# A change to a kernel

A Trainium2 kernel in raw Bass. Each change is traced through the code before it is run; then its result is given, and at the end why.

## The inputs

From the reference program:

~~~python
kernel_name = 'mk_seq_preln_d1_jaxref_r4_531247'
_drawn_inputs = setup_inputs
def setup_inputs(seed: int=0):
    np.random.seed(seed)
    _w = jnp.asarray
    def _L0_attn_setup():
        import jax, jax.numpy as jnp
        import numpy as np
        D_MODEL = 256
        NHEAD = 16
        HEAD_DIM = D_MODEL // NHEAD
        key = jax.random.key(seed)
        ks = jax.random.split(key, 5)
        s = 1.0 / np.sqrt(D_MODEL)
        x = jax.random.normal(ks[0], (4, 512, D_MODEL), dtype=jnp.float32)
        W_qkv = jax.random.uniform(ks[1], (D_MODEL, 3 * D_MODEL), jnp.float32, -s, s)
        b_qkv = jax.random.uniform(ks[2], (3 * D_MODEL,), jnp.float32, -s, s)
        W_out = jax.random.uniform(ks[3], (D_MODEL, D_MODEL), jnp.float32, -s, s)
        b_out = jax.random.uniform(ks[4], (D_MODEL,), jnp.float32, -s, s)
        return {'x': x, 'W_qkv': W_qkv, 'b_qkv': b_qkv, 'W_out': W_out, 'b_out': b_out}
    _L0_attn_in = _L0_attn_setup()
    def _L0_ffn_setup():
        import jax, jax.numpy as jnp
        import numpy as np
        B, L, D, H, E, TOP_K = (4, 512, 256, 1024, 8, 2)
        LN_EPS = 1e-05
        key = jax.random.key(seed)
        ks = jax.random.split(key, 8)
        x = jax.random.normal(ks[0], (B, L, D), dtype=jnp.float32)
        gate_w = jax.random.normal(ks[1], (D, E), dtype=jnp.float32) / np.sqrt(D)
        w1 = jax.random.normal(ks[2], (E, D, H), dtype=jnp.float32) / np.sqrt(D)
        b1 = jnp.zeros((E, H), dtype=jnp.float32)
        w2 = jax.random.normal(ks[3], (E, H, D), dtype=jnp.float32) / np.sqrt(H)
        b2 = jnp.zeros((E, D), dtype=jnp.float32)
        gamma = jnp.ones((D,), dtype=jnp.float32)
        beta = jnp.zeros((D,), dtype=jnp.float32)
        return {'x': x, 'gate_w': gate_w, 'w1': w1, 'b1': b1, 'w2': w2, 'b2': b2, 'gamma': gamma, 'beta': beta}
    _L0_ffn_in = _L0_ffn_setup()
    _d = {'L0_attn_x': _L0_attn_in['x'], 'L0_attn_W_qkv': _L0_attn_in['W_qkv'], 'L0_attn_b_qkv': _L0_attn_in['b_qkv'], 'L0_attn_W_out': _L0_attn_in['W_out'], 'L0_attn_b_out': _L0_attn_in['b_out'], 'L0_ffn_gate_w': _L0_ffn_in['gate_w'], 'L0_ffn_w1': _L0_ffn_in['w1'], 'L0_ffn_b1': _L0_ffn_in['b1'], 'L0_ffn_w2': _L0_ffn_in['w2'], 'L0_ffn_b2': _L0_ffn_in['b2'], 'L0_ffn_gamma': _L0_ffn_in['gamma'], 'L0_ffn_beta': _L0_ffn_in['beta']}
    _x0 = _d['L0_attn_x']
    _d['L0_attn_x'] = jax.random.normal(jax.random.fold_in(jax.random.key(seed), 1), (8, 512, 256), dtype=_x0.dtype)
    del _x0
    return _d
def setup_inputs(seed=0):
    import zlib
    import numpy as np
    out = dict(_drawn_inputs(seed))
    spreads = {'L0_ffn_b1': (0.0, 0.314),
     'L0_ffn_b2': (0.0, 0.1),
     'L0_ffn_gamma': (1.0, 0.2),
     'L0_ffn_beta': (0.0, 0.1)}
    factors = {}
    for name, (base, spread) in spreads.items():
        noise = np.random.default_rng([zlib.crc32(name.encode()), seed]).standard_normal(out[name].shape)
        drawn = base * np.exp(spread * noise) if base else spread * noise
        out[name] = jnp.asarray(drawn.astype(out[name].dtype))
    for name, factor in factors.items():
        out[name] = (out[name] * factor).astype(out[name].dtype)
    return out
~~~

## The kernel

This version passes the check below. Parts that the changes do not touch are left out, as marked.

~~~python
import math
from contextlib import ExitStack
import concourse.bass as bass
import concourse.mybir as mybir
ALU = mybir.AluOpType
ACT = mybir.ActivationFunctionType
AX = mybir.AxisListType
F32 = mybir.dt.float32
F16 = mybir.dt.float16
BF16 = mybir.dt.bfloat16
I32 = mybir.dt.int32
P = 128
# ... lines 13 to 16 left out
        self.base, self.at, self.end = base, start, end
    def take(self, words, dt=F32, **dims):
        a, self.at = self.at, self.at + words
        assert self.at <= self.end, (self.at, self.end)
        v = self.base[:, a:a + words]
        if dt != F32:
            v = v.bitcast(dt)
        if dims:
            names = list(dims)
            v = v.rearrange(f"p ({' '.join(names)}) -> p {' '.join(names)}", **{k: dims[k] for k in names[1:]})
        return v
# ... lines 28 to 30 left out
    def wait_ge(self, sem, value):
        if value > self.past.get(sem, 0):
            self.past[sem] = value
            self.engine.wait_ge(sem, value)
class Steps:
    def __init__(self, sem):
        self.sem, self.count = sem, 0
    def mark(self, instruction):
        instruction.then_inc(self.sem, 1)
        self.count += 1
        return self.count
def build(nc, t):
    B, T, D = t["L0_attn_x"].shape
    E, _, F = t["L0_ffn_w1"].shape
    HD = 16
    H = D // HD
    SCALE = HD ** -0.5
    KC = D // P
# ... lines 49 to 52 left out
    HG = 4
    NG = H // HG
    UNITS = B * NG
# ... lines 56 to 61 left out
    PAIR, HALF_ROWS = 2, P // 2
    HQ = HG // PAIR
    STACK, TOPS = 3 * HD, 2
    BITS, SHIFT = 11, 13
    EW = 2 * KC * F
    HALF = EW // 4
    LATE = 2
    MIDDLE = range(2, E - LATE)
    EARLY = B
# ... lines 71 to 85 left out
    WIDTH = [P * c for c in CHUNKS]
    ctx = ExitStack()
    with ctx:
        sems = {}
        def sem(name):
            if name not in sems:
                sems[name] = ctx.enter_context(nc.semaphore(name))
            return sems[name]
        def dram(name, shape, dt):
            return nc.dram_tensor(name, shape, dt).ap()
        qk_dram = dram("qk_parts", (2, B, H, 3, HD, T), F16)
        v_dram = dram("v_rows", (B, T, H, HD), F32)
        o_dram = dram("weighed_values", (2, P, T), F32)
        inverse_dram = dram("inverse_sums", (2, HG, T), F32)
# ... lines 100 to 105 stand in the diff
        arena = ctx.enter_context(nc.sbuf_tensor("arena", [P, WORDS], F32))
        banks = ctx.enter_context(nc.psum_tensor("banks", [P, 8, 512], F32))
        keep = Area(arena, 0, 3088)
        ident = keep.take(P)
        ident_h = keep.take(P // 2, F16)
        mask_b = keep.take(P // 2, BF16)
        upper_b = keep.take(P // 2, BF16)
        ones_b = keep.take(P // 2, BF16)
        prefer = keep.take(E)
        gamma = keep.take(D)
        beta = keep.take(D)
        b_out = keep.take(D)
        w_out = keep.take(KC * D, k=KC, n=D)
        gate_w = keep.take(KC * E, k=KC, e=E)
        iota_16 = keep.take(P // 2, F16)
        token_of = keep.take(NT, I32)
        spare_row = keep.take(LOCAL, I32)
# ... lines 123 to 129 stand in the diff
        taken = keep.take(E)
        so_far = [keep.take(E) for _ in PARTS[:ALL + 1]]
        slot_token = [keep.take(n * c + LOCAL, I32) for _, n, _, c in PARTS]
        b1_now = [keep.take(FC) for _ in range(2)]
        share = keep.take(TC * E, c=TC, e=E)
        weight = [keep.take(TC) for _ in range(2)]
        weight_u = [keep.take(TC) for _ in range(2)]
        HEAD = keep.at
        S_TOP, S_SCALE, S_TMP, S_UNDO = stat[:, 0:8], stat[:, 8:12], stat[:, 16:24], stat[:, 24:28]
        UNDO_1, UNDO_2 = stat[:, 28:29], stat[:, 29:30]
        SCALE_W = [S_SCALE[:, 0:1], S_SCALE[:, 1:2]]
        SCALE_X, SCALE_H = S_SCALE[:, 2:3], S_SCALE[:, 3:4]
        Q_OWN, Q_ALL, Q_TMP, Q_SCALE, Q_UNDO = (qk_stat[:, a:a + n] for a, n in ((0, 4), (4, 4), (8, 4), (12, 2), (14, 2)))
        EXP_SCALE = qk_stat[:, 16:17]
        a2 = Area(arena, HEAD, WORDS)
        lent = Area(weights, (E - LATE) * EW, E * EW)
# ... lines 146 to 148 left out
        PT_AT, PT_LEN = (0, 640, 1024, 512), TT * (TT + 1) // 2 * P
        p_T = [area.take(HG * PT_LEN, h=HG, c=PT_LEN) for area in (lent, a2)]
        V_WIDE, V_LEN = 2 * HG * HD, TT * 2 * HG * HD
        v_one = [area.take(V_LEN) for area in (lent, a2)]
        v_blocks = [x[:, 0:TT * V_WIDE].rearrange("p (t d) -> p t d", t=TT) for x in v_one]
        LENT = -(-(HG * PT_LEN + V_LEN) // HALF)
        assert LENT == late_dram.shape[0] and LENT * HALF == 3 * EW // 2
        o_raw = a2.take(T)
        o_dense = [a2.take(T) for _ in range(KC)]
        o_inverse = [a2.take(T) for _ in range(KC)]
        sums = [a2.take(HG * TT) for _ in range(2)]
        turned = a2.take(KC * T, k=KC, t=T)
        x2 = a2.take(TT * D, t=TT, d=D)
        rows = a2.take(TT * D, t=TT, d=D)
        W_AT = a2.at
        w_parts = a2.take(EW // 4, F16, s=2, w=F)
# ... lines 165 to 170 stand in the diff
        top_T = a2.take(P // 2, F16)
        moments = a2.take(TT * 6, t=TT, s=6)
        mean_var = a2.take(TT * 2, t=TT, s=2)
        newton = [a2.take(2 * TT, n=2, t=TT) for _ in range(3)]
        shift = a2.take(2 * TT, n=2, t=TT)
        one_more = a2.take(TT)
        logit = a2.take(TT * E, t=TT, e=E)
        g1, g2 = a2.take(TT * E, t=TT, e=E), a2.take(TT * E, t=TT, e=E)
        first, second, gap, one, share_1 = (a2.take(TT) for _ in range(5))
        choice = a2.take(TT * TOPK * E, t=TT, k=TOPK, e=E)
        orders = a2.take(TT * TOPK, t=TT, k=TOPK)
        chosen = a2.take(TT * E // 2, BF16, t=TT, e=E)
        before = a2.take(TT * E, t=TT, e=E)
# ... lines 184 to 188 left out
        a1 = Area(weights, MIDDLE.start * EW, MIDDLE.stop * EW)
# ... lines 190 to 220 left out
        w_sb = weights[:, :].rearrange("p (e w) -> p e w", e=E)
        w_16 = weights[:, :].bitcast(F16).rearrange("p (e m k s w) -> p e m k s w", e=E, m=2, k=2, s=2)
        matrices = [(e_, m_) for e_ in [*range(E - LATE, E), *range(E - LATE)] for m_ in range(2)]
        pieces = [(e_, m_, k_) for e_ in range(E) for m_ in range(2) for k_ in range(2)]
        late_pieces = pieces[4 * (E - LATE):4 * (E - LATE) + LENT]
# ... lines 226 to 228 left out
        for i in range(W_SPLITS):
            s_ = 0 if i < LENT else i % 2
# ... lines 231 to 234 left out
        def parts_of(i):
            e_, m_, k_ = splits[i]
            return (w_high, w_low) if i < LENT else (w_16[:, e_, m_, k_, 0, :], w_16[:, e_, m_, k_, 1, :])
        UNIT = 48
# ... lines 239 to 246 left out
        def at(tick, stage, n):
            table_of.setdefault(tick, []).append((stage, n))
        for u in range(UNITS):
# ... lines 250 to 254 left out
            at(base + 45, "mask", (u, 2))
            if u + 1 < UNITS:
                at(base - 14, "top_split", u + 1)
                at(base + 5, "top_turn", u + 1)
                at(base + 10, "top_copy", u + 1)
                at(base + 16, "top_in", u + 1)
            if u + 3 < UNITS:
                at(base - 4, "load_unit", u + 3)
            if u + 1 < UNITS:
                at(base + 54, "load_v", u + 1)
            after = base + UNIT
            for i, kt in enumerate(W_ORDER):
                at(after + (6, 16, 24, 34)[i], "weigh", (u, kt))
            at(after + 41, "copy_o", u)
# ... lines 269 to 286 stand in the diff
            at(base - 20, "load_raw", i)
            at(base, "high_weights", i)
            at(base + 9, "low_weights", i)
            if i < LENT:
                at(base + 15, "store_weights", i)
        for i in range(LENT):
            at(UNITS * UNIT - 4, "load_late", i)
        ranked_at = {}
        for b in range(B):
            base = (b + 1) * NG * UNIT
            at(base + 142, "load_again", b)
            at(base + 186, "with_bias", b)
            base += 78 if b == B - 1 else 8
            for half in range(2):
                at(base + 175 + 12 * half, "out_proj", (b, half))
                at(base + 181 + 12 * half, "copy_out", (b, half))
                at(base + 193 + 12 * half, "add_out", (b, half))
# ... lines 304 to 329 left out
            for step in range(6):
                at(base + 461 + 3 * step, "gate_weights", (b, step))
                at(base + 478 + 3 * step, "rank", (b, step))
            at(base + 505, "shares_out", b)
            for tt in range(TT):
                at(base + 506 + 12 * tt, "place", (b, tt))
            ranked_at[b] = base + 496
        for i, (batches, _, _, _) in enumerate(PARTS):
            base = max(ranked_at[batches - 1] + 16, 7 * NG * UNIT + 88) + (168 if i > ALL else 0)
            for step in range(16):
                at(base + 3 * step, "lay_out", (i, step))
            if i <= ALL:
                at(base + (8 if i == 0 else 56), "table", i)
            for e_ in range(E + 1):
# ... lines 344 to 351 stand in the diff
            if j + 1 < TILES:
                at(base, "turn", j + 1)
                at(base + 2, "bias", j + 1)
                at(base + 3, "turn_high", j + 1)
                at(base + 5, "turn_low", j + 1)
                for c2 in range(FC // 2):
                    at(base + 21 + 5 * c2, "hidden", (j + 1, c2))
                    at(base + 26 + 5 * c2, "gelu", (j + 1, c2))
                    at(base + 29 + 5 * c2, "split_hidden", (j + 1, c2))
                at(base + 46, "weigh_b2", j + 1)
            if j >= 0:
                for p in range(FC // 2):
                    at(base + 1 + 5 * p, "expert_out", (j, p))
                at(base + 25, "make_y", j)
                if j + 2 < TILES:
                    at(base + 8, "gather", j + 2)
# ... lines 368 to 375 left out
        for stage, n in timetable:
# ... lines 377 to 434 left out
        def rows_of(vector):
            return vector.partition_broadcast(P)
# ... lines 437 to 440 left out
        def tensor(pe):
# ... lines 442 to 452 left out
            def project(b):
                w.wait_ge(sem("w_qkv_in"), 48)
                w.wait_ge(sem("xT"), 2 * b + 2)
                for half in range(2):
                    for s in range(2):
                        tt = half * 2 + s
                        for k in range(KC):
                            m = pe.matmul(banks[:, (4, 7)[half], s * D:(s + 1) * D],
# ... lines 461 to 491 left out
            def maxima_scores(u, slot, j):
                half = slice(HALF_ROWS * j, HALF_ROWS * j + STACK)
# ... lines 494 to 496 left out
                for h, qt, to in blocks:
                    pe.matmul(bank[:, to:to + (qt + 1) * P], q_st[u % 4][half, h, qt * P:qt * P + P],
                              k_st[u % 4][half, h, 0:(qt + 1) * P], start=(to == 0), stop=False, skip_group_check=True)
# ... lines 500 to 516 left out
            def scores_T(u, i, number):
                j, blocks = E_USES[i]
                half = slice(HALF_ROWS * j, HALF_ROWS * j + STACK + TOPS)
                if before_use[number] is not None:
                    w.wait_ge(*turn_free(number))
                for h, kt, to in blocks:
                    m = pe.matmul(turn_bank(number)[:, to:to + T - kt * P], k_st[u % 4][half, h, kt * P:kt * P + P],
                                  q_st[u % 4][half, h, kt * P:T], start=True, stop=True)
# ... lines 525 to 564 left out
            def out_proj(b, half):
                w.wait_ge(sem("o_divided"), KC * (b + 1))
                w.wait_ge(sem("vectors_in"), 96)
                bank = take_side("out_proj", (b, half))
                for s in range(2):
                    tt = 2 * half + s
# ... lines 571 to 609 left out
            def expert_weights(j, m_):
                return weights[:, :].bitcast(F16)[:, bass.ds(expert_of[j] * (2 * EW) + m_ * EW, EW)]
            def hidden(j, c2):
# ... lines 613 to 619 left out
                w.wait_ge(sem("late_in"), 16 * LENT)
# ... lines 621 to 681 left out
        def scalar(act):
# ... lines 683 to 688 left out
            def load_weights(e_, m_):
                act.dma_start(
                    w_sb[:, e_, m_ * EW // 2:(m_ + 1) * EW // 2].rearrange("p (c n) -> p c n", c=(KC, FC)[m_]),
                    t[("L0_ffn_w1", "L0_ffn_w2")[m_]][e_].rearrange("(c p) n -> p c n", p=P)).then_inc(
                    sem(f"w_in{m_}{e_}"), 16)
# ... lines 694 to 724 left out
                    act.activation(qk_full[number % 2], banks[:, 5 + c % 2, :], ACT.Identity, bias=b_qk[:, c:c + 1],
                                   scale=scale).then_inc(sem("qk_full"), 1)
                    if b == 0 and c == 0:
                        normalise(1)
                    if c == 1 and b + 1 < B:
                        turn(b + 1)
                    if (b, c) == (B - 1, 2):
                        w.wait_ge(sem("first_top"), 1)
                        copy_tops(banks[:, O_BANK, :]).then_inc(sem("first_top_copied"), 1)
            def copy_tops(bank):
                return act.copy(top_T[0:TOPS * HG * TT, :], bank.bitcast(F16)[0:TOPS * HG * TT, 0:P])
            def exponentials(u, i):
                for s in range(2):
# ... lines 738 to 744 stand in the diff
                    h, kt, _ = blocks[0]
                    if kt == 2:
                        act.activation(p_T[u % 2][:, j:HG:PAIR, 2 * T:PT_LEN], bank.rearrange("p (h c) -> p h c", h=2),
                                       ACT.Exp, scale=EXP_SCALE).then_inc(sem("exped"), 1)
                    else:
                        act.activation(p_T[u % 2][:, PAIR * h + j, PT_AT[kt]:PT_AT[kt] + T], bank, ACT.Exp,
                                       scale=EXP_SCALE).then_inc(sem("exped"), 1)
            def top_copy(u):
                w.wait_ge(sem("side_made"), side_made("top_turn", u))
                w.wait_ge(sem("top_in"), 16 * PAIR * TOPS * u)
                copy_tops(side_bank("top_turn", u)).then_inc(sem("act_freed"), 1)
            def copy_o(u):
                w.wait_ge(sem("weighed"), TT * (u + 1))
# ... lines 758 to 783 left out
            def copy_out(b, half):
                w.wait_ge(sem("side_made"), side_made("out_proj", (b, half)))
                if b > 0:
                    w.wait_ge(sem("side_made"), side_made("gate", b - 1))
                act.copy(turned[:, half, :], side_bank("out_proj", (b, half))).then_inc(sem("act_freed"), 1)
# ... lines 789 to 799 left out
            def high_weights(i):
                w.wait_ge(sem("scales"), 1)
                w.wait_ge(sem(f"raw_in{raw_buffer[i]}"), 16 * raw_count[i])
                if 0 < i < LENT:
                    w.wait_ge(sem("w_stored"), 32 * i)
                act.activation(parts_of(i)[0], w_raw[raw_buffer[i]], ACT.Copy, scale=SCALE_W[splits[i][1]]).then_inc(
                    sem("w_high"), 1)
            def load_late(i, e_, m_, k_):
                w.wait_ge(sem("weighed"), TT * (UNITS - 1))
                w.wait_ge(sem("w_stored"), 32 * LENT)
                act.dma_start(w_16[:, e_, m_, k_, :, :], late_dram[i]).then_inc(sem("late_in"), 16)
# ... lines 811 to 829 left out
            def weigh_b2(j):
# ... lines 831 to 836 left out
                for c in range(CHUNKS[j]):
                    m = act.activation(weighed_b2[j % 2][:, c, :], b2_all[:, bass.ds(expert * D, D)], ACT.Copy,
# ... lines 839 to 889 left out
        def vector(v):
# ... lines 891 to 934 left out
            def qk_scales():
                w.wait_ge(sem("w_qkv_in"), 48)
                for i in range(2):
                    v.tensor_reduce(Q_OWN[:, i:i + 1], w_qkv[:, :, i * D:(i + 1) * D], AX.XY, ALU.max,
                                    apply_absolute_value=True)
                    m = v.tensor_reduce(Q_OWN[:, 2 + i:3 + i], b_qk[:, KC * i:KC * (i + 1)], AX.X, ALU.max,
                                        apply_absolute_value=True)
# ... lines 942 to 963 left out
            def project(b, following):
                for half in range(2):
                    w.wait_ge(sem("v_made"), 2 * b + half + 1)
                    if b > 0:
                        w.wait_ge(sem("v_store"), 16 * b)
                    v.tensor_tensor(
                        v_out[:, 2 * half:2 * half + 2, :].rearrange("p s (g d h) -> p s g h d", g=NG, h=HG),
                        banks[:, (4, 7)[half], :].rearrange("p (s g h d) -> p s g h d", s=2, g=NG, h=HG),
                        b_v.rearrange("p (g h d) -> p g h d", g=NG, h=HG).unsqueeze(1).broadcast_to(
                            [P, 2, NG, HG, HD]), ALU.add).then_inc(sem("v_added"), 1)
                for c in range(2 * KC):
                    number = 2 * KC * b + c
                    for _ in range(8):
                        next(following, None)
                    if b >= OPEN:
                        for slot in opening[c]:
                            maxima(b - OPEN, slot)
# ... lines 981 to 1001 stand in the diff
                m = own.mark(v.scalar_tensor_tensor(S_TOP[:, 3:4], S_TOP[:, 2:3], float(D), S_TOP[:, 0:1],
                                                    ALU.mult, ALU.mult))
                w.wait_ge(own.sem, m)
                m = own.mark(both(S_TOP[:, 3:4], S_TOP[:, 3:4], S_TOP[:, 4:5], ALU.add))
                w.wait_ge(own.sem, m)
                m = own.mark(v.tensor_scalar(S_TMP[:, 0:4].bitcast(I32), S_TOP[:, 0:4].bitcast(I32), 23, None,
                                             ALU.logical_shift_right))
                w.wait_ge(own.sem, m)
                m = own.mark(v.tensor_scalar(S_TMP[:, 0:4].bitcast(I32), S_TMP[:, 0:4].bitcast(I32), 80.0, 200.0,
                                             ALU.max, ALU.min))
                w.wait_ge(own.sem, m)
                own.mark(v.tensor_scalar(S_TMP[:, 4:8].bitcast(I32), S_TMP[:, 0:4].bitcast(I32), -1.0,
                                         float(127 * 2 + 14), ALU.mult, ALU.add))
                m = own.mark(v.tensor_scalar(S_TMP[:, 0:4].bitcast(I32), S_TMP[:, 0:4].bitcast(I32), -14.0, None, ALU.add))
                w.wait_ge(own.sem, m)
                own.mark(v.tensor_scalar(S_SCALE.bitcast(I32), S_TMP[:, 4:8].bitcast(I32), 23, None, ALU.logical_shift_left))
                m = own.mark(v.tensor_scalar(S_UNDO.bitcast(I32), S_TMP[:, 0:4].bitcast(I32), 23, None,
# ... lines 1019 to 1022 left out
            def maxima(u, slot):
# ... lines 1024 to 1027 left out
                if slot == 4:
                    m = v.tensor_reduce(out[:, :, :, 1], pair.rearrange("p j (h k) -> p j h k", h=2), AX.X, ALU.max,
                                        negate=True)
                elif slot % 2 == 0:
                    m = v.tensor_reduce(out[:, :, slot // 2, 3], pair, AX.X, ALU.max, negate=True)
                else:
                    v.tensor_reduce(out[:, :, slot // 2, 2], pair[:, :, 0:3 * P], AX.X, ALU.max, negate=True)
                    m = v.tensor_reduce(out[:, :, slot // 2, 0], pair[:, :, 3 * P:T], AX.X, ALU.max, negate=True)
                m.then_inc(sem("maxed"), 1)
            def invert(u):
# ... lines 1038 to 1041 left out
            def add_out(b, half):
                w.wait_ge(sem("with_bias"), b + 1)
                w.wait_ge(*side_out("out_proj", (b, half)))
                own_x = x2[:, 2 * half:2 * half + 2, :]
                v.tensor_tensor(own_x, turned[:, half, :].rearrange("p (s d) -> p s d", s=2), own_x,
# ... lines 1047 to 1077 left out
            def choose(b, step):
# ... lines 1079 to 1084 left out
                if part == 0:
                    i = v.tensor_reduce(top_, src, AX.X, ALU.max)
# ... lines 1087 to 1090 left out
                elif part == 3:
                    i = v.tensor_reduce(order, g1, AX.X, ALU.max)
# ... lines 1093 to 1127 left out
            def rank_of(b, step):
# ... lines 1129 to 1150 left out
                elif step == 2:
                    i = v.tensor_reduce(rank, by_choice, AX.X, ALU.add)
# ... lines 1153 to 1164 left out
            def low_weights(i):
                w.wait_ge(sem("w_high"), i + 1)
                if 0 < i < LENT:
                    w.wait_ge(sem("w_stored"), 32 * i)
                high, low = parts_of(i)
                v.scalar_tensor_tensor(low, w_raw[raw_buffer[i]], SCALE_W[splits[i][1]], high, ALU.mult,
                                       ALU.subtract).then_inc(sem("w_low"), 1)
            laid_at = [0]
            def lay_out(i, step):
# ... lines 1174 to 1201 left out
                elif step in (5, 6, 7, 8):
# ... lines 1203 to 1206 left out
                    elif step == 6:
                        m = own.mark(v.tensor_reduce(odd[:, 0:1], odd, AX.X, ALU.add))
# ... lines 1209 to 1227 left out
                elif step == 13:
                    own.mark(v.tensor_tensor(taken, taken, newly, ALU.add))
                    m = own.mark(v.tensor_reduce(own_tiles, ended[:, 0:n, :], AX.X, ALU.add))
# ... lines 1231 to 1237 left out
            def lay_slots(i, e_):
                if e_ == E and i < ALL:
# ... lines 1240 to 1242 left out
                to = v.value_load(first_chunk[0:1, e_:e_ + 1], min_val=0, max_val=PARTS[i][1] * PARTS[i][3])
                if e_ == E:
                    v.tensor_copy(slot_token[i][:, bass.ds(to, LOCAL)], spare_row).then_inc(sem("laid_out"), 1)
                    return
                rows_from = table[:, e_, 0:LOCAL]
                if i > 0:
                    start = v.value_load(source_chunk[0:1, e_:e_ + 1], min_val=0, max_val=LOCAL)
                    rows_from = table[:, e_, bass.ds(start, LOCAL)]
                m = v.tensor_copy(slot_token[i][:, bass.ds(to, LOCAL)], rows_from)
                if e_ < E - 1 or i >= ALL:
# ... lines 1253 to 1255 left out
            def stage_bias(j):
# ... lines 1257 to 1260 left out
                v.tensor_copy(b1_now[j % 2], b1_sb.rearrange("p e c -> p (e c)")[:, bass.ds(which * FC, FC)]).then_inc(
                    sem("staged"), 1)
            def turn_low(j):
# ... lines 1264 to 1279 left out
                v.tensor_reduce(weight[s][:, 0:n], share[:, 0:n, :], AX.X, ALU.add).then_inc(sem("weight"), 1)
# ... lines 1281 to 1300 left out
                    w.wait_ge(sem("added"), 16 * CHUNKS_TO[j - 1])
                for c in range(CHUNKS[j]):
                    m = v.scalar_tensor_tensor(y[s][:, c, :], banks[:, 6, c * D:(c + 1) * D],
                                               weight_u[s][:, c:c + 1], weighed_b2[s][:, c, :], ALU.mult, ALU.add)
                m.then_inc(sem("y_made"), 1)
            numbers()
            for _ in know_rows(0):
                pass
            qk_scales()
            for _ in know_rows(1):
                pass
            qk_scales_2()
            v.memset(rows[:, :, :], 0.0).then_inc(sem("rows_zero"), 1)
            for b in range(B):
# ... lines 1315 to 1324 stand in the diff
                if stage == "combo":
                    later, slot = divmod(M_SLOTS * n[0] + n[1] + AHEAD, M_SLOTS)
                    if later < UNITS:
                        maxima(later, slot)
# ... lines 1329 to 1335 stand in the diff
                    find_scales_2()
                elif stage == "low_weights":
                    low_weights(n)
                elif stage == "add_out":
                    add_out(*n)
                elif stage == "moments":
                    moments_of(*n)
                elif stage == "variance":
                    variance(n)
                elif stage == "rsqrt":
                    rsqrt(*n)
                elif stage == "shifts":
                    shifts(n)
                elif stage == "gamma" and n >= B - 2:
# ... lines 1350 to 1373 left out
        def gpsimd(g):
# ... lines 1375 to 1383 left out
                            channel_multiplier=1)
            g.affine_select(out=ident_h, in_=ident_h, compare_op=ALU.not_equal, fill=1.0, base=0, pattern=[[-1, P]],
                            channel_multiplier=1)
            g.affine_select(out=mask_b, in_=mask_b, compare_op=ALU.is_ge, fill=NEG, base=0, pattern=[[-1, P]],
                            channel_multiplier=1)
            g.affine_select(out=upper_b, in_=upper_b, compare_op=ALU.is_gt, fill=0.0, base=0, pattern=[[1, P]],
                            channel_multiplier=-1)
            g.iota(b_out[:, 0:P].bitcast(I32), [[1, P]], base=0, channel_multiplier=0)
            g.iota(b_out[:, P:P + E].bitcast(I32), [[-1, E]], base=E, channel_multiplier=0)
            g.iota(spare_row, [[0, LOCAL]], base=N, channel_multiplier=1)
            g.iota(token_of, [[P, NT]], base=0, channel_multiplier=1).then_inc(sem("consts"), 1)
            w.wait_ge(sem("qk_own"), 1)
            g.partition_all_reduce(Q_ALL, Q_OWN, P, bass.bass_isa.ReduceOp.max).then_inc(sem("qk_all"), 1)
            g.memset(v_blocks[1][:, :, HG * HD:V_WIDE], 1.0)
# ... lines 1398 to 1404 stand in the diff
                if u > 1:
                    w.wait_ge(sem("side_made"), side_made("top_turn", u - 1))
                elif u == 1:
                    w.wait_ge(sem("first_top"), 1)
                m = own.mark(g.tensor_scalar(top_small, top[u % 2], 2.0 ** -SHIFT, None, ALU.mult))
                w.wait_ge(own.sem, m)
                m = own.mark(g.tensor_copy(top_part[:, 0], top_small))
                w.wait_ge(own.sem, m)
                g.tensor_tensor(top_part[:, 1], top_small, top_part[:, 0], ALU.subtract).then_inc(sem("top_split"), 1)
            def divide(b, k):
                for half in range(2):
                    w.wait_ge(sem(f"inverse_moved{half}"), 16 * (KC * b + k + 1))
                    w.wait_ge(sem(f"o_moved{half}"), 32 * (KC * b + k + 1))
                g.tensor_tensor(o_inverse[k], o_dense[k], o_inverse[k], ALU.mult).then_inc(sem("o_divided"), 1)
            def place(b, tt):
# ... lines 1420 to 1424 left out
                for k in range(TOPK):
                    g.indirect_dma_start(
                        slots_dram[:, :], bass.IndirectOffsetOnAxis(slot_index[b % 2][:, tt, k:k + 1], 0),
# ... lines 1428 to 1441 left out
            def gather(j):
# ... lines 1443 to 1451 left out
                for c in range(CHUNKS[j]):
                    g.indirect_dma_start(
                        gathered[j % 3][:, c, :], None, rows_dram[:, :],
                        bass.IndirectOffsetOnAxis(slot_of(j, c), 0)).then_inc(sem(f"gathered{j % 3}"), 16)
# ... lines 1456 to 1459 left out
            def scatter(j):
                w.wait_ge(sem("y_made"), j + 1)
                w.wait_ge(sem("acc_out"), 16 * PARTS[PART_OF[j]][0])
                for c in range(CHUNKS[j]):
                    if j > 0 and (c == 0 or PART_OF[j] >= ALL):
                        w.wait_ge(sem("added"), 16 * (CHUNKS_TO[j] + c))
                    g.indirect_dma_start(
                        acc_dram[:, :], bass.IndirectOffsetOnAxis(slot_of(j, c), 0),
                        y[j % 2][:, c, :], None, compute_op=ALU.add).then_inc(sem("added"), 16)
            top_split(0)
            for stage, n in timetable:
                if stage == "mask":
                    mask(*n)
                elif stage == "top_split":
                    top_split(n)
                elif stage == "divide":
# ... lines 1476 to 1485 stand in the diff
                    g.tensor_tensor(x2, x2, over_tiles(b_out), ALU.add).then_inc(sem("with_bias"), 1)
                elif stage == "gamma" and n < B - 2:
                    w.wait_ge(sem("rows_scaled"), n + 1)
                    m = own.mark(g.tensor_tensor(rows, rows, over_tiles(gamma), ALU.mult))
                elif stage == "beta" and n < B - 2:
                    w.wait_ge(own.sem, m)
                    g.tensor_tensor(rows, rows, over_tiles(beta), ALU.add).then_inc(
                        sem("beta_added"), 1)
                elif stage == "gather":
                    gather(n)
                elif stage == "scatter":
                    scatter(n)
        def sync(sp):
            w = Once(sp)
            sp.dma_start(w_qkv, t["L0_attn_W_qkv"].rearrange("(k p) n -> p k n", p=P)).then_inc(sem("w_qkv_in"), 16)
            bias = t["L0_attn_b_qkv"]
            sp.dma_start(b_qk, bias[0:2 * D].rearrange("(c p) -> p c", p=P), allow_slow_non_contiguous=True).then_inc(
                sem("w_qkv_in"), 16)
            sp.dma_start(b_v, rows_of(bias[2 * D:3 * D])).then_inc(sem("w_qkv_in"), 16)
            w.wait_ge(sem("numbers"), 1)
            sp.dma_start(gamma, rows_of(t["L0_ffn_gamma"])).then_inc(sem("vectors_in"), 16)
            sp.dma_start(beta, rows_of(t["L0_ffn_beta"])).then_inc(sem("vectors_in"), 16)
            sp.dma_start(b_out, rows_of(t["L0_attn_b_out"])).then_inc(sem("vectors_in"), 16)
            sp.dma_start(w_out, t["L0_attn_W_out"].rearrange("(k p) n -> p k n", p=P)).then_inc(sem("vectors_in"), 16)
            sp.dma_start(gate_w, t["L0_ffn_gate_w"].rearrange("(k p) e -> p k e", p=P)).then_inc(sem("vectors_in"), 16)
            sp.dma_start(b1_sb, t["L0_ffn_b1"].rearrange("e (c p) -> p e c", p=P),
                         allow_slow_non_contiguous=True).then_inc(sem("vectors_in"), 16)
            sp.dma_start(slots_dram.rearrange("(e p c) o -> p e (c o)", e=E, p=P),
                         spare_row.unsqueeze(1).broadcast_to([P, E, LOCAL])).then_inc(sem("spare_slots"), 16)
            w.wait_ge(sem("rows_zero"), 1)
            sp.dma_start(rows_dram[N:N + P, 0:D], rows[:, 0, :]).then_inc(sem("spare_rows"), 16)
            sp.dma_start(rows_dram[N:N + P, D:ROW], rows[:, 1, 0:E]).then_inc(sem("spare_rows"), 16)
            for b in range(PARTS[0][0], B):
                sp.dma_start(rows_dram[b * T:(b + 1) * T, 0:D].rearrange("(t p) d -> p t d", p=P), rows).then_inc(
                    sem("spare_rows"), 16)
                sp.dma_start(rows_dram[b * T:(b + 1) * T, D:ROW].rearrange("(t p) e -> p t e", p=P),
                             rows[:, :, 0:E]).then_inc(sem("spare_rows"), 16)
            w.wait_ge(sem("spare_rows"), 32 * (B - PARTS[0][0] + 1))
            sp.dma_start(acc_dram[N:N + P, :], rows[:, 0, :]).then_inc(sem("spare_acc"), 16)
            def load_unit(u):
                b, g = divmod(u, NG)
                s = u % 4
                if u >= 4:
                    w.wait_ge(sem("scored_T"), BANKS_A_UNIT * (u - 3))
                w.wait_ge(sem("memory_set"), 1)
                w.wait_ge(*qk_stored(g // 2, b))
                w.wait_ge(*qk_stored(KC + g // 2, b))
                for j in range(PAIR):
                    here = slice(HALF_ROWS * j, HALF_ROWS * j + STACK)
                    for stack, which in ((q_st[s], 0), (k_st[s], 1)):
                        sp.dma_start(stack[here, :, :],
                                     qk_dram[which, b, g * HG + j:(g + 1) * HG:PAIR].rearrange("h s d t -> (s d) h t")
                                     ).then_inc(sem(f"qk_in{s}"), 16)
            def load_v(u):
                b, g = divmod(u, NG)
# ... lines 1541 to 1547 stand in the diff
            def keep_o(u):
                w.wait_ge(sem("o_copied"), u + 1)
                if u >= 2:
                    w.wait_ge(sem(f"o_moved{u % 2}"), 32 * (u // 2))
                sp.dma_start(o_dram[u % 2], o_raw).then_inc(sem("o_kept"), 16)
            def move_o(u):
                b, g = divmod(u, NG)
                k, half = divmod(g, 2)
                if b > 0:
                    w.wait_ge(sem("o_divided"), KC * (b - 1) + k + 1)
                w.wait_ge(sem("o_kept"), 16 * (u + 1))
                if u >= 2:
                    w.wait_ge(sem(f"inverse_kept{u % 2}"), 16 * (u // 2))
                heads = o_dram[u % 2].rearrange("(h s) t -> h s t", h=HG)
                sp.dma_start(o_dense[k][HG * HD * half:HG * HD * (half + 1), :], heads[:, 0:HD, :]).then_inc(
                    sem(f"o_moved{u % 2}"), 16)
                sp.dma_start(sums[u % 2], heads[:, HD, :].rearrange("h (a c) -> h a c", c=HG * TT)).then_inc(
                    sem(f"o_moved{u % 2}"), 16)
            def keep_inverse(u):
# ... lines 1567 to 1569 left out
                sp.dma_start(inverse_dram[u % 2].rearrange("h (a c) -> (h a) c", c=HG * TT), sums[u % 2]).then_inc(
                    sem(f"inverse_kept{u % 2}"), 16)
            def move_inverse(u):
                b, g = divmod(u, NG)
                k, half = divmod(g, 2)
# ... lines 1575 to 1577 left out
                sp.dma_start(o_inverse[k][HG * HD * half:HG * HD * (half + 1), :],
                             inverse_dram[u % 2].unsqueeze(1).broadcast_to([HG, HD, T])).then_inc(
                    sem(f"inverse_moved{u % 2}"), 16)
            def load_raw(i, e_, m_, k_):
                if raw_before[i] is not None:
                    w.wait_ge(sem("w_low"), raw_before[i] + 1)
                elif i > 0:
                    w.wait_ge(sem("w_stored"), 32 * LENT)
                n = (KC, FC)[m_]
                sp.dma_start(
                    w_raw[raw_buffer[i]].rearrange("p (c n) -> p c n", c=n // 2),
                    t[("L0_ffn_w1", "L0_ffn_w2")[m_]][e_].rearrange("(c p) n -> p c n", p=P)[
                        :, k_ * (n // 2):(k_ + 1) * (n // 2), :]).then_inc(sem(f"raw_in{raw_buffer[i]}"), 16)
            def store_weights(i):
                w.wait_ge(sem("w_low"), i + 1)
                for s_, part in enumerate(parts_of(i)):
                    sp.dma_start(late_dram[i, :, s_, :], part).then_inc(sem("w_stored"), 16)
            def load_again(b):
                if b > 0:
                    w.wait_ge(sem("acc_out"), 16 * b)
                sp.dma_start(x2, t["L0_attn_x"][b].rearrange("(t p) d -> p t d", p=P)).then_inc(sem("x_again"), 16)
            def load_table(i):
                batches = PARTS[i][0]
                for half in range(2):
                    w.wait_ge(sem(f"placed{half}"), 16 * TT * TOPK * ((batches + 1 - half) // 2))
# ... lines 1603 to 1605 left out
                sp.dma_start(table[:, :, 0:LOCAL], slots_dram.rearrange("(e p c) o -> p e (c o)", e=E, p=P)).then_inc(
                    sem("table_in"), 16)
            def top_in(u):
# ... lines 1609 to 1613 left out
                for s in range(TOPS):
                    for j in range(PAIR):
                        row, first_row = HALF_ROWS * j + STACK + s, (PAIR * s + j) * HQ * TT
                        sp.dma_start(q_st[u % 4][row:row + 1, :, :].rearrange("o h (t c) -> o (h t) c", c=P),
                                     top_T[first_row:first_row + HQ * TT, :]).then_inc(sem("top_in"), 16)
            for b in range(B):
                for c in range(2 * KC):
                    if c == 0:
                        w.wait_ge(sem("v_added"), 2 * b + 2)
                        w.wait_ge(sem("memory_set"), 1)
                        sp.dma_start(v_dram[b].rearrange("(t p) h d -> p t (h d)", p=P),
# ... lines 1625 to 1627 left out
                    for block, part in enumerate(((0, 1, 0), (0, 0, 1))[which]):
                        sp.dma_start(qk_dram[which, b, head:head + P // HD, block, :, :], qk_part[b % 2][c][:, part, :]).then_inc(
# ... lines 1630 to 1636 left out
            for stage, n in timetable:
# ... lines 1638 to 1646 left out
                    move_o(n)
                elif stage == "keep_inverse":
                    keep_inverse(n)
                elif stage == "move_inverse":
                    move_inverse(n)
                elif stage == "store_weights":
                    store_weights(n)
                elif stage == "load_raw":
                    load_raw(n, *splits[n])
                elif stage == "table":
                    load_table(n)
                elif stage == "b2":
                    w.wait_ge(sem("weighed"), TT * UNITS)
# ... lines 1660 to 1665 stand in the diff
                                 rows).then_inc(sem("rows_out"), 16)
                elif stage == "shares_out":
                    w.wait_ge(sem("shares"), n + 1)
                    sp.dma_start(rows_dram[n * T:(n + 1) * T, D:ROW].rearrange("(t p) e -> p t e", p=P),
                                 shares).then_inc(sem("shares_out"), 16)
                elif stage == "acc_out":
                    w.wait_ge(sem("summed"), n + 1)
                    sp.dma_start(acc_dram[n * T:(n + 1) * T, :].rearrange("(t p) d -> p t d", p=P), x2).then_inc(
                        sem("acc_out"), 16)
            w.wait_ge(sem("added"), 16 * CHUNKS_TO[TILES])
        block = ctx.enter_context(nc.Block())
        block.tensor(tensor)
        block.scalar(scalar)
# ... lines 1679 to 1699 left out
~~~

## The check

Each version is built for the chip and then run in the instruction-level simulator with its race detector on. The run must end, and the outputs must be finite and agree with the reference within bounds. A version can fail by a data race, a semaphore race, a deadlock, NaN or inf, wrong values, a read of memory that it has not written, or a refusal by the build. The simulator fills memory that was never written with NaN and refuses most reads of bytes that still belong to an earlier tile.

## Change 1, to the kernel above

~~~diff
--- before.py
+++ after.py
@@ -100,6 +100,7 @@
         rows_dram = dram("token_rows", (N + P, ROW), F32)
         acc_dram = t["out"]
         slots_dram = dram("slot_tokens", (E * N, 1), I32)
+        tops_dram = dram("tops_of_rows", (P, 5), F32)
         late_dram = dram("late_weights", (6, P, 2, HALF), F16)
         weights = ctx.enter_context(nc.sbuf_tensor("weights", [P, E * EW], F32))
         WORDS = 20440
@@ -123,7 +124,7 @@
         running = keep.take(E)
         b1_sb = keep.take(E * FC, e=E, c=FC)
         stat = keep.take(32)
-        tops = keep.take(2 * E, m=2, e=E)
+        tops = keep.take(2 * 2 * E, m=2, h=2, e=E)
         qk_stat = keep.take(24)
         tile_f = keep.take(TILES)
         tile_of = keep.take(TILES, I32)
@@ -165,6 +166,7 @@
         w_high, w_low = w_parts[:, 0, :], w_parts[:, 1, :]
         w_raw = [a2.take(HALF), w_parts.rearrange("p s w -> p (s w)").bitcast(F32)]
         W_END = a2.at
+        all_rows_tops = w_raw[1][:, 0:5 * P]
         top = [a2.take(HG * TT, j=PAIR, h=HQ, t=TT) for _ in range(2)]
         top_small = a2.take(HG * TT, j=PAIR, h=HQ, t=TT)
         top_part = a2.take(TOPS * HG * TT // 2, F16, s=TOPS, j=PAIR, h=HQ, t=TT)
@@ -269,18 +271,20 @@
             late = u >= UNITS - 2
             at(after + 51, "keep_o", u)
             at(after + (84 if late else 70), "move_o", u)
-            at(after + (130 if late else 98), "invert", u)
-            at(after + (136 if late else 104), "keep_inverse", u)
-            at(after + (176 if late else 128 if u % NG else 158), "move_inverse", u)
+            at(after + (130 if late else 102), "invert", u)
+            at(after + (136 if late else 112), "keep_inverse", u)
+            at(after + (176 if late else 136 if u % NG else 158), "move_inverse", u)
             if u % 2 == 1:
                 at(after + (216 if late else 156), "divide", divmod(u // 2, KC))
         for i in range(len(matrices) - EARLY):
             at(i * 36 + 30, "load_weights", i + EARLY)
-            at(i * 36 + 90, "magnitude", i + EARLY)
-        at(8 * 36 + 60, "find_scales", 0)
-        at(8 * 36 + 74, "all_tops", 0)
-        at(8 * 36 + 92, "find_scales_2", 0)
-        split_ticks = [392 + 32 * i for i in range(LENT)]
+            at(i * 36 + 92, "magnitude", (i + EARLY, 0))
+            at(i * 36 + 110, "magnitude", (i + EARLY, 1))
+        at(8 * 36 + 70, "find_scales", 0)
+        at(8 * 36 + 80, "keep_tops", 0)
+        at(8 * 36 + 90, "spread_tops", 0)
+        at(8 * 36 + 110, "find_scales_2", 0)
+        split_ticks = [404 + 38 * i for i in range(LENT)]
         split_ticks += [base + tick for base in range(3 * NG * UNIT, 7 * NG * UNIT, NG * UNIT)
                         for tick in (66, 84, 114, 130, 146, 162, 178)][:W_SPLITS - LENT]
         for i, base in enumerate(split_ticks):
@@ -344,8 +348,8 @@
                 at(base + (54 if i == 0 else 80) + 4 * e_, "lay_slots", (i, e_))
         over = UNITS * UNIT
         TILE_TICKS = 42
-        at(over - 58, "gather", 0)
-        at(over - 52, "gather", 1)
+        at(over - 27, "gather", 0)
+        at(over - 10, "gather", 1)
         at(over + 36, "b2", 0)
         for j in range(-1, TILES):
             base = over + 58 + TILE_TICKS * j
@@ -738,7 +742,7 @@
                     if u >= 2:
                         w.wait_ge(sem("weighed"), TT * (u - 1))
                     else:
-                        w.wait_ge(sem("tops"), 2 * LATE)
+                        w.wait_ge(sem("tops"), 2 * 2 * LATE)
                     j, blocks = E_USES[2 * i + s]
                     w.wait_ge(sem("scored_T"), exp_use(u, 2 * i + s) + 1)
                     bank = turn_bank(first_use[("combo", (u, i))] + s)
@@ -981,21 +985,26 @@
                     w.wait_ge(sem("qk_full"), number + 1)
                     both(qk_part[b % 2][c][:, 1, :], qk_full[number % 2], qk_part[b % 2][c][:, 0, :], ALU.subtract).then_inc(
                         sem("qk_low"), 1)
-            def magnitude(i):
+            def magnitude(i, halves):
                 e_, m_ = matrices[i]
                 w.wait_ge(sem(f"w_in{m_}{e_}"), 16)
-                v.tensor_reduce(tops[:, m_, e_:e_ + 1], w_sb[:, e_, m_ * EW // 2:(m_ + 1) * EW // 2], AX.X, ALU.max,
-                                apply_absolute_value=True).then_inc(sem("tops"), 1)
+                for half in halves:
+                    a = m_ * EW // 2 + half * EW // 4
+                    v.tensor_reduce(tops[:, m_, half, e_:e_ + 1], w_sb[:, e_, a:a + EW // 4], AX.X, ALU.max,
+                                    apply_absolute_value=True).then_inc(sem("tops"), 1)
             def find_scales():
                 w.wait_ge(sem("vectors_in"), 96)
-                w.wait_ge(sem("tops"), 2 * E)
-                v.tensor_reduce(S_TMP[:, 0:2], tops, AX.X, ALU.max)
+                w.wait_ge(sem("tops"), 2 * 2 * E)
+                v.tensor_reduce(S_TMP[:, 0:2], tops, AX.XY, ALU.max)
                 v.tensor_reduce(S_TMP[:, 2:3], gamma, AX.X, ALU.max, apply_absolute_value=True)
                 v.tensor_reduce(S_TMP[:, 3:4], beta, AX.X, ALU.max, apply_absolute_value=True)
                 v.tensor_reduce(S_TMP[:, 4:5], b1_sb, AX.XY, ALU.max, apply_absolute_value=True).then_inc(sem("own_tops"), 1)
             def find_scales_2():
-                w.wait_ge(sem("all_tops"), 1)
+                w.wait_ge(sem("all_tops"), 16)
                 root = math.ceil(math.sqrt(D))
+                m = own.mark(v.tensor_reduce(S_TOP[:, 0:5], all_rows_tops.rearrange("p (q c) -> p c q", c=5), AX.X,
+                                             ALU.max))
+                w.wait_ge(own.sem, m)
                 m = own.mark(v.scalar_tensor_tensor(S_TOP[:, 2:3], S_TOP[:, 2:3], float(root), S_TOP[:, 3:4],
                                                     ALU.mult, ALU.add))
                 w.wait_ge(own.sem, m)
@@ -1315,10 +1324,10 @@
                 i = (b + 1) // 2 + 1
                 project(b, know_rows(i) if b % 2 == 1 and i < len(together) else iter(()))
                 if b % 2 == 0 and b > 0:
-                    magnitude(b - 2)
-                    magnitude(b - 1)
-            magnitude(B - 2)
-            magnitude(B - 1)
+                    magnitude(b - 2, (0, 1))
+                    magnitude(b - 1, (0, 1))
+            magnitude(B - 2, (0, 1))
+            magnitude(B - 1, (0, 1))
             for slot in range(AHEAD - 2 * M_SLOTS):
                 maxima(2, slot)
             for stage, n in timetable:
@@ -1329,7 +1338,7 @@
                 elif stage == "invert":
                     invert(n)
                 elif stage == "magnitude":
-                    magnitude(n)
+                    magnitude(n[0], n[1:])
                 elif stage == "find_scales":
                     find_scales()
                 elif stage == "find_scales_2":
@@ -1398,7 +1407,7 @@
             for s in range(4):
                 m = g.memset(k_st[s], float(2 ** SHIFT))
             m.then_inc(sem("memory_set"), 1)
-            w.wait_ge(sem("tops"), 2 * LATE)
+            w.wait_ge(sem("tops"), 2 * 2 * LATE)
             g.memset(v_blocks[0][:, :, HG * HD:V_WIDE], 1.0).then_inc(sem("ones_set"), 1)
             def top_split(u):
                 w.wait_ge(sem("maxed"), M_SLOTS * (u + 1))
@@ -1476,10 +1485,6 @@
                     divide(*n)
                 elif stage == "place":
                     place(*n)
-                elif stage == "all_tops":
-                    w.wait_ge(sem("own_tops"), 1)
-                    g.partition_all_reduce(S_TOP[:, 0:5], S_TMP[:, 0:5], P, bass.bass_isa.ReduceOp.max).then_inc(
-                        sem("all_tops"), 1)
                 elif stage == "with_bias":
                     w.wait_ge(sem("x_again"), 16 * (n + 1))
                     w.wait_ge(sem("vectors_in"), 96)
@@ -1541,7 +1546,7 @@
                 if u >= 2:
                     w.wait_ge(sem("weighed"), TT * (u - 1))
                 w.wait_ge(sem("v_store"), 16 * (b + 1))
-                w.wait_ge(sem("tops"), 2 * LATE)
+                w.wait_ge(sem("tops"), 2 * 2 * LATE)
                 sp.dma_start(v_blocks[u % 2][:, :, 0:HG * HD],
                              v_dram[b].rearrange("(t p) h d -> p t (h d)", p=P)[
                                  :, :, g * HG * HD:(g + 1) * HG * HD]).then_inc(sem(f"v_in{u % 2}"), 16)
@@ -1660,6 +1665,13 @@
                     sp.dma_start(b2_all, rows_of(t["L0_ffn_b2"].rearrange("e d -> (e d)"))).then_inc(sem("b2_in"), 16)
                 elif stage == "load_again":
                     load_again(n)
+                elif stage == "keep_tops":
+                    w.wait_ge(sem("own_tops"), 1)
+                    sp.dma_start(tops_dram, S_TMP[:, 0:5]).then_inc(sem("tops_kept"), 16)
+                elif stage == "spread_tops":
+                    w.wait_ge(sem("tops_kept"), 16)
+                    sp.dma_start(all_rows_tops, tops_dram.rearrange("q c -> (q c)").partition_broadcast(P)).then_inc(
+                        sem("all_tops"), 16)
                 elif stage == "rows_out":
                     w.wait_ge(sem("beta_added"), n + 1)
                     sp.dma_start(rows_dram[n * T:(n + 1) * T, 0:D].rearrange("(t p) d -> p t d", p=P),
~~~

### Trace

Step 1. The hunks, in order.
- `tops_dram` (P, 5) F32 is a new DRAM buffer.
- `tops` grows from 2*E to 2*2*E words, with axes m, h, e.
- `all_rows_tops` is a new name over `w_raw[1][:, 0:5 * P]`.
- Timetable: `invert`, `keep_inverse` and `move_inverse` move later. `magnitude` splits into two half stages per matrix. `find_scales`, `find_scales_2` and the split ticks move. `all_tops` goes; `keep_tops` and `spread_tops` arrive.
- `gather` 0 and 1 move to `over - 27` and `over - 10`.
- `exponentials`: its `tops` threshold doubles.
- `magnitude(i, halves)`, `find_scales` and `find_scales_2`: new operands, new counts, and one added reduce into `S_TOP`.
- The early calls pass `(0, 1)`; the dispatch passes `n[0], n[1:]`.
- GpSimd: the `tops` threshold doubles and the partition reduce is removed.
- Sync: the `load_v` threshold doubles; two DMA stages are added, with semaphores `tops_kept` and `all_tops`.

Step 2. Sizes. From the inputs B=8, T=512, D=256, E=8, F=1024, so KC=2 and EW = 2*2*1024 = 4096. `w_parts` takes EW//4 = 1024 words and `w_raw[1]` is all of it as F32. `0:5 * P` is 640 words, inside it. `tops` adds 16 words (64 bytes) per partition to `keep`. The growth is small, and the `keep` total depends on lines left out.

Step 3. Do the halves cover each matrix? The old span was `m_ * EW // 2` to `(m_ + 1) * EW // 2`: 2048 words, 0 to 2047 for m_=0. The new `a = m_ * EW // 2 + half * EW // 4` gives 0 and 1024, each for 1024 words; for m_=1 it gives 2048 and 3072. They are covered exactly. The output `tops[:, m_, half, e_:e_ + 1]` is [P,1], and each cell is written once. `find_scales` reduces [P,2,2,8] over XY into [P,2], so the meaning is kept.

Step 4. The early thresholds, `2 * 2 * LATE` = 8. `matrices` begins with experts 6 and 7, so indices 0 to 3 are the late matrices. The calls at b=2 mark 4 increments (indices 0 and 1), and those at b=4 mark 4 more (2 and 3). A count of 8 therefore means all four late matrices have been read, the same point as 4 was before. All increments come from one engine in FIFO order. The lent space is freed correctly.

Step 5. The new route for the maxima. `keep_tops` waits `own_tops` 1, which the last reduce of `find_scales` raises. VectorE is FIFO, so `S_TMP[:, 0:5]` has been written by then. `spread_tops` waits `tops_kept` 16, and the Trainium skill (DMA) says that only the full 16 means all data landed, so the DRAM read is ordered. `find_scales_2` waits `all_tops` 16 and reads flat index q*5+c through `p (q c) -> p c q`, reducing q: the output is [P,5], in the old order. An `own` mark and wait stand before `S_TOP[:, 2:3]` is used. The later overwrite of `S_TMP` follows both DMAs transitively.

Step 6. Who else touches `w_parts` meanwhile? `high_weights` starts with `w.wait_ge(sem("scales"), 1)`, and `low_weights` follows `w_high`. A load into raw buffer 1 after the first LENT pieces waits `w_stored` 32*LENT. The line that raises `scales`, and any early alias of W_AT to W_END, are left out.

Step 7. Does the vector queue reach the count that `find_scales` waits for? The wait is `w.wait_ge(sem("tops"), 2 * 2 * E)` = 32. The early calls cover matrices 0 to 7 (b=2, 4, 6 and the two after the loop): 16 increments. The timetable must supply the other 16 before `find_scales`.
- EARLY = B = 8 and len(matrices) = 16, so i runs 0 to 7.
- i=0: matrix 8, half 0 at tick 92 and half 1 at tick 110.
- i=4: matrix 12, at 236 and 254.
- i=7: matrix 15, at 252+92 = 344 and 252+110 = 362.
- `find_scales` is at 8*36+70 = 358.
So 358 comes before 362. In the former timetable the last magnitude was at 342 and `find_scales` at 348, so the order was right there.

Step 8. Does the order of ticks decide issue order? `at` files entries under `table_of.setdefault(tick, [])`, and each engine walks `for stage, n in timetable`. The lines that flatten the table are left out. Insertion order cannot serve as tick order, since units are entered with bases far apart, so a walk by tick is what the structure implies. On that walk VectorE emits `magnitude (15, 0)`, then the `find_scales` wait, then `magnitude (15, 1)`.

Step 9. Following it: at `find_scales` the count is 16 from the early calls, 14 from matrices 8 to 14, whose last half is at 6*36+110 = 326, and 1 from (15, 0): 31. The wait needs 32. The only increments of `tops` printed are those in `magnitude`, on this same queue, and the missing one is behind the wait. `Once` does not suppress the wait, as no printed earlier vector wait on `tops` reaches 32. VectorE stops. `own_tops` never rises, so `keep_tops` holds the sync queue, `all_tops` never comes and `scales` is not set.

Step 10. The other moves. For odd u, `move_inverse` at 136 (158 for u%NG equal to 0) still precedes `divide` at 156, since odd u is never 0 modulo 4; the late units keep 176 before 216. `invert` 102, `keep_inverse` 112 and `move_inverse` 136 stay in sequence after `move_o` 70. `gather` 0 and 1 at over-27 and over-10 precede the first tile stages at over+16 and later. `spread_tops` at 378 precedes `find_scales_2` at 398, the first `load_raw` at 384 and the first `high_weights` at 404. None of these adds a cycle.

Step 11. Weighing. Step 9 is a wait on an increment placed four ticks later in the same in-order queue, met on every schedule. The small growth of `keep` is a lesser risk of a build refusal, and the alias of `w_parts` seems ordered by `scales`. The forecast is a deadlock on VectorE at `find_scales`, with `tops` at 31 of 32.

Verdict before the run: it deadlocks (chance of passing: 4 in 100).

### Result

The version deadlocked.

~~~text
DeadlockException: Deadlock detected!
simulate(): machine quiescent with 40 timeline(s) still parked — deadlock:
  core 0 I-1030: parked on SemWait { wait: SyncWait { sync_type: semaphore, id: 111, ant_name: Some("maxed"), wait_mode: sem_ge_imm, wait_value: Some(51), wait_reg: None }, receive_overhead_ns: 29 }
  core 0 I-19508: parked on SemWait { wait: SyncWait { sync_type: semaphore, id: 117, ant_name: Some("scored_T"), wait_mode: sem_ge_imm, wait_value: Some(82), wait_reg: None }, receive_overhead_ns: 8 }
  core 0 I-22512: parked on SemWait { wait: SyncWait { sync_type: semaphore, id: 170, ant_name: Some("tops"), wait_mode: sem_ge_imm, wait_value: Some(32), wait_reg: None }, receive_overhead_ns: 7 }
[cut]
~~~

## Trying a fix

Steps 7 to 9 found this fault. I-22512, parked on `tops` at 32, fits `find_scales` at tick 358, before the last half `magnitude` at 362; the parked `maxed` and `scored_T` waits are likely downstream. The repair must place `find_scales` after tick 362 and before `keep_tops` at 368.

~~~diff
--- before.py
+++ after.py
@@ -281,5 +281,5 @@
             at(i * 36 + 92, "magnitude", (i + EARLY, 0))
             at(i * 36 + 110, "magnitude", (i + EARLY, 1))
-        at(8 * 36 + 70, "find_scales", 0)
+        at(8 * 36 + 76, "find_scales", 0)
         at(8 * 36 + 80, "keep_tops", 0)
         at(8 * 36 + 90, "spread_tops", 0)
~~~

At tick 364 all 16 early and 16 timetable increments precede the wait for 32, and the DMAs at 368 and 378 and `find_scales_2` at 398 keep their order. No thresholds or sizes change. The remaining risk is hidden behind the stop: `all_rows_tops` may overlap an earlier use of the `w_parts` words that a left-out line makes, or another moved stage may wait wrongly. The printed waits suggest neither. Chance of passing: 86 in 100.

The patched version passed the check.

The run confirms that `at(8 * 36 + 76, "find_scales", 0)`, tick 364, ends the deadlock; the patched version was not run on a chip. It cures the fault and gives up no part of the change. "The repair must place" is too strong: half 1 of `magnitude` could instead move below tick 358, and before `keep_tops` is not required, since sync waits on `own_tops`. The run does not test `keep_tops` or the gather moves alone.

## Why change 1 failed

A wait on an in-order queue is safe only if every increment that it counts and that the same queue issues stands before it. The rule comes from the code and from the Trainium skill: its page on hangs names unsatisfiable semaphore waits as a cause, and its PSUM page calls the VectorE queue strict FIFO. Before the change the order of the timetable protected these lines. A chip would hang too (not run).

The trace in hindsight. The forecast was right: steps 7 and 9 decided it. Step 8 rested on left-out lines that flatten the table; the results support tick order, since moving one stage by six ticks let the check pass. Step 6 left open the line that raises `scales` and earlier aliases of `w_parts`; the patched version keeps `all_rows_tops`, and the simulator finds no race there, which settles nothing about the chip. The build risk in step 11 is also gone: the failing version built and ran, and the patched version keeps the larger `tops`.

To carry over. When a stage in a hand-written timetable is split or moved, check for each wait that every increment which it counts and which its own in-order queue issues is placed ahead of it.
